# A change to a kernel

A Trainium2 kernel in Tile for eight cores. Each change is traced through the code before it is run; then its result is given, and at the end why.

## The inputs

From the reference program:

~~~python
kernel_name = 'mk_adaln_d1_jaxref_r4_4d9074'
~~~

The reference program's inputs, by name, type and shape, before any split over the cores:

~~~text
L0_attn_x: bfloat16 [4, 1024, 256]
L0_attn_Wq: bfloat16 [256, 256]
L0_attn_Wv: bfloat16 [256, 256]
L0_attn_Wo: bfloat16 [256, 256]
L0_attn_Wg: bfloat16 [256, 256]
L0_attn_beta: bfloat16 [16]
L0_attn_ln_gamma: bfloat16 [256]
L0_attn_ln_beta: bfloat16 [256]
L0_ffn_Wg: bfloat16 [256, 8]
L0_ffn_bg: bfloat16 [8]
L0_ffn_W1: bfloat16 [8, 256, 1024]
L0_ffn_b1: bfloat16 [8, 1024]
L0_ffn_W2: bfloat16 [8, 1024, 256]
L0_ffn_b2: bfloat16 [8, 256]
L0_c: bfloat16 [4, 256]
L0_wmod: bfloat16 [256, 1536]
~~~

## The kernel

This version passes the check below.

~~~python
import numpy as np
import concourse.bass as bass
from concourse import mybir
from concourse.kernels.custom_comms.operand import get_peer_info
from concourse.libnrt import PhysicalAddress, logical_to_physical_core_id
BF = mybir.dt.bfloat16
F32 = mybir.dt.float32
I32 = mybir.dt.int32
U32 = mybir.dt.uint32
I16 = mybir.dt.int16
ALU = mybir.AluOpType
ACT = mybir.ActivationFunctionType
AX = mybir.AxisListType
D = 256
NT = 4
E = 8
FF = 1024
N0 = 160
NR = N0 - 128
BS = 64
NOV = 1
NBX = 12
W = E * N0
BIG = 512.0
CAP = 1229.0
GROUPS = [list(range(8))]
PIECES = ((0, 1), (2, 3))
def _rank_pa(arm, r):
    phys = logical_to_physical_core_id(arm.logical - arm.logical % 8 + r, arm.node_id_4)
    return PhysicalAddress.from_phys(phys, node_id=arm.node_id_4)
def input_shard_spec():
    return {
        "L0_attn_x": (("core_a", "core_b"), None, None),
        "L0_c": (("core_a", "core_b"), None),
    }
def _consts():
    import ml_dtypes
    p = np.arange(128)
    ident = np.eye(128)
    ut = (p[:, None] < p[None, :]).astype(np.float64)
    ones = np.ones((128, 128))
    cd = np.eye(128) - 1.0 / 256
    co = np.full((128, 128), -1.0 / 256)
    ranku = ut + BIG * np.eye(128)
    base = np.concatenate([ident, ut, ones, cd, co, ranku], 1).astype(ml_dtypes.bfloat16)
    core = np.zeros((8, 128, 32 + 128), np.float32)
    for c in range(8):
        for j in range(2):
            for h in range(16):
                core[c, :, j * 16 + h] = (j * 8 + p // 16 == h) * (c % 2)
        for r in range(8):
            core[c, r, 32:] = 1.0 if r < c else 0.0
    small = np.zeros((128, 48), np.float32)
    small[:, 0:8] = np.arange(8)
    small[:, 8:16] = N0 + 64.0 * np.arange(8)
    small[:, 16:28] = np.arange(NBX)
    small[:, 28:32] = p[:, None] // 32 == np.arange(4)
    return base, core, small
def kernel(tc, ins, outs):
    nc = tc.nc
    V, S, G, T = nc.vector, nc.scalar, nc.gpsimd, nc.tensor
    base_np, core_np, small_np = _consts()
    base_d = nc.inline_tensor(base_np, name="cbase")
    core_d = nc.inline_tensor(core_np, name="ccore")
    small_d = nc.inline_tensor(small_np, name="csmall")
    x_in = ins["L0_attn_x"]
    pid = nc.sync.partition_id()
    half = nc.sync.snap(pid % 2)
    from contextlib import ExitStack
    with ExitStack() as st:
        cp = st.enter_context(tc.tile_pool(name="const", bufs=1))
        wp = st.enter_context(tc.tile_pool(name="work", bufs=3))
        sta = ExitStack()
        ap = sta.enter_context(tc.tile_pool(name="att", bufs=1))
        ps = sta.enter_context(tc.tile_pool(name="ps", bufs=6, space=bass.MemoryType.PSUM))
        psm = sta.enter_context(tc.tile_pool(name="psm", bufs=1, space=bass.MemoryType.PSUM))
        cnt_i = [0]
        cur = [cp]
        def sb(shape, dt=F32, name=None, pool=None):
            pool = pool or cur[0]
            cnt_i[0] += 1
            return pool.tile(shape, dt, name=(name or "t") + str(cnt_i[0]))
        def pst(shape, dt=F32):
            cnt_i[0] += 1
            return ps.tile(shape, dt, tag="g", name="g" + str(cnt_i[0]))
        x_own = sb([128, NT, D], BF, "xo")
        nc.sync.dma_start(out=x_own[:], in_=x_in[0, bass.ds(half * 512, 512), :].rearrange("(i p) d -> p i d", p=128))
        base = sb([128, 768], BF, "base")
        nc.scalar.dma_start(out=base[:], in_=base_d[:, :])
        ident, ut, ones = base[:, 0:128], base[:, 128:256], base[:, 256:384]
        cd, co = base[:, 384:512], base[:, 512:640]
        ranku = base[:, 640:768]
        x_prev = sb([128, NT, D], BF, "xp")
        nc.sync.dma_start(out=x_prev[:], in_=x_in[0, 0:512, :].rearrange("(i p) d -> p i d", p=128))
        ccol = sb([128, 2], BF, "cc")
        nc.scalar.dma_start(out=ccol[:], in_=ins["L0_c"][0, :].rearrange("(k p) -> p k", p=128))
        bet16 = sb([16, 1], BF, "b16")
        nc.scalar.dma_start(out=bet16[:], in_=ins["L0_attn_beta"].rearrange("(p o) -> p o", o=1))
        betc = sb([128, 2], BF, "bc")
        bsrc = ins["L0_attn_beta"]
        for j in range(2):
            nc.scalar.dma_start(
                out=betc[:, j : j + 1],
                in_=bsrc[j * 8 : (j + 1) * 8].rearrange("(h o) -> h o", o=1).unsqueeze(1).to_broadcast([8, 16, 1]),
            )
        cur[0] = ap
        wnat = {}
        for nm in ("Wv", "Wq", "Wg", "Wo"):
            wnat[nm] = sb([128, 2, D], BF, nm)
            nc.sync.dma_start(out=wnat[nm][:], in_=ins["L0_attn_" + nm].rearrange("(k p) d -> p k d", p=128))
        wmod = sb([128, 2, 1536], BF, "wmod")
        nc.sync.dma_start(out=wmod[:], in_=ins["L0_wmod"].rearrange("(k p) d -> p k d", p=128))
        cur[0] = cp
        core = sb([128, 160], F32, "core")
        nc.sync.dma_start(out=core[:], in_=core_d[bass.ds(pid, 1), :, :].rearrange("o p f -> (o p) f"))
        small = sb([128, 48], F32, "small")
        nc.scalar.dma_start(out=small[:], in_=small_d[:, :])
        gbcol = sb([128, 2, 2], BF, "gb")
        nc.scalar.dma_start(out=gbcol[:, 0, :], in_=ins["L0_attn_ln_gamma"].rearrange("(k p) -> p k", p=128))
        nc.scalar.dma_start(out=gbcol[:, 1, :], in_=ins["L0_attn_ln_beta"].rearrange("(k p) -> p k", p=128))
        wr = sb([128, 2, E], BF, "wr")
        nc.scalar.dma_start(out=wr[:], in_=ins["L0_ffn_Wg"].rearrange("(k p) e -> p k e", p=128))
        bg = sb([1, E], BF, "bgr")
        nc.scalar.dma_start(out=bg[:], in_=ins["L0_ffn_bg"].rearrange("(o e) -> o e", o=1))
        b1n = sb([64, 128], BF, "b1n")
        nc.scalar.dma_start(out=b1n[:], in_=ins["L0_ffn_b1"].rearrange("e (f p) -> (e f) p", p=128))
        b2 = sb([8, D], BF, "b2")
        nc.scalar.dma_start(out=b2[:], in_=ins["L0_ffn_b2"][:, :])
        w1 = sb([128, E, 2, FF], BF, "w1")
        w2 = sb([128, E, 8, D], BF, "w2")
        for e in range(E):
            nc.sync.dma_start(out=w1[:, e], in_=ins["L0_ffn_W1"][e].rearrange("(k p) f -> p k f", p=128))
            nc.sync.dma_start(out=w2[:, e], in_=ins["L0_ffn_W2"][e].rearrange("(k p) f -> p k f", p=128))
        iota = sb([128, N0 + BS], I16, "iota")
        G.iota(iota[:], [[1, N0 + BS]], base=int(BIG), channel_multiplier=0)
        mhalf = sb([128, 8], F32, "mh")
        G.memset(mhalf[:], -0.5)
        onesf = sb([128, 512], F32, "onesf")
        G.memset(onesf[:], 1.0)
        def rstd_of(var_ap, n):
            ve = sb([128, n], F32, "ve")
            V.tensor_scalar(out=ve[:], in0=var_ap, scalar1=1e-5, scalar2=None, op0=ALU.add)
            r = sb([128, n], F32, "rs")
            G.tensor_tensor(out=r[:], in0=ve[:], in1=mhalf[:, 0:n], op=ALU.pow)
            return r
        def layernorm(xs, outdt=BF):
            stt = sb([128, NT, 6], F32, "st")
            mv = sb([128, NT, 2], F32, "mv")
            for i in range(NT):
                V.bn_stats(out=stt[:, i, :], in_=xs[:, i, :])
                V.bn_aggr(out=mv[:, i, :], in_=stt[:, i, :])
            r = rstd_of(mv[:, :, 1], NT)
            xn = sb([128, NT, D], outdt, "xn")
            for i in range(NT):
                V.tensor_scalar(out=xn[:, i, :], in0=xs[:, i, :], scalar1=mv[:, i, 0:1], scalar2=r[:, i : i + 1], op0=ALU.subtract, op1=ALU.mult)
            return xn
        warm = sb([128, 1], F32, "warm", cp)
        S.activation(out=warm[:], in_=mhalf[:, 0:1], func=ACT.Gelu_apprx_tanh)
        cur[0] = ap
        def tanh(out, in_, scale):
            S.activation(out=out, in_=in_, func=ACT.Tanh, scale=scale)
        tcol = sb([128, 2], F32, "tc")
        tanh(tcol[:], ccol[:], 0.5)
        s2 = sb([128, 2], F32, "s2")
        V.scalar_tensor_tensor(out=s2[:], in0=tcol[:], scalar=1.0, in1=ccol[:], op0=ALU.add, op1=ALU.mult)
        sc = sb([128, 2], BF, "sc")
        V.tensor_scalar(out=sc[:], in0=s2[:], scalar1=0.5, scalar2=None, op0=ALU.mult)
        scb = sb([128, 2, 128], BF, "scb")
        V.tensor_copy(out=scb[:], in_=sc[:].unsqueeze(2).to_broadcast([128, 2, 128]))
        mc_ps = psm.tile([128, 8], F32, name="mc_ps", tag="sm")
        for n, blk in enumerate((0, 1, 2, 3, 6, 7, 8, 9)):
            for k in range(2):
                T.matmul(mc_ps[:, n : n + 1], lhsT=wmod[:, k, blk * 128 : (blk + 1) * 128], rhs=sc[:, k : k + 1], start=(k == 0), stop=(k == 1))
        mcol = sb([128, 8], F32, "mcol", cp)
        V.tensor_copy(out=mcol[:], in_=mc_ps[:])
        for c0 in (2, 6):
            V.tensor_scalar(out=mcol[:, c0 : c0 + 2], in0=mcol[:, c0 : c0 + 2], scalar1=1.0, scalar2=None, op0=ALU.add)
        sa, ca1, sbt, cb1 = mcol[:, 0:2], mcol[:, 2:4], mcol[:, 4:6], mcol[:, 6:8]
        mr_ps = pst([128, 512])
        for n, c0 in enumerate((512, 1280)):
            for k in range(2):
                T.matmul(mr_ps[:, n * 256 : (n + 1) * 256], lhsT=scb[:, k, :], rhs=wmod[:, k, c0 : c0 + 256], start=(k == 0), stop=(k == 1))
        sgn = sb([128, 512], F32, "sgn")
        V.tensor_scalar(out=sgn[:], in0=mr_ps[:], scalar1=0.0, scalar2=2.0, op0=ALU.is_ge, op1=ALU.mult)
        V.tensor_scalar(out=sgn[:], in0=sgn[:], scalar1=-1.0, scalar2=None, op0=ALU.add)
        grow = sb([128, 512], F32, "grow", cp)
        V.tensor_tensor(out=grow[:], in0=sgn[:], in1=mr_ps[:], op=ALU.mult)
        V.scalar_tensor_tensor(out=grow[:], in0=grow[:], scalar=0.25, in1=sgn[:], op0=ALU.max, op1=ALU.mult)
        garow = sb([128, D], F32, "garow")
        V.tensor_scalar(out=garow[:], in0=grow[:, 0:256], scalar1=0.5, scalar2=None, op0=ALU.mult)
        gbrow = grow[:, 256:512]
        lamc = sb([128, 2], F32, "lamc")
        tanh(lamc[:], betc[:], 0.5)
        V.tensor_scalar(out=lamc[:], in0=lamc[:], scalar1=0.5, scalar2=0.5, op0=ALU.mult, op1=ALU.add)
        lam16 = sb([16, 1], F32, "l16")
        tanh(lam16[:], bet16[:], 0.5)
        V.tensor_scalar(out=lam16[:], in0=lam16[:], scalar1=0.5, scalar2=0.5, op0=ALU.mult, op1=ALU.add)
        pw = sb([16, 512], F32, "pw")
        V.memset(pw[:, 0:1], 1.0)
        V.tensor_tensor_scan(out=pw[:, 1:512], data0=lam16[:].to_broadcast([16, 511]), data1=onesf[0:16, 1:512], initial=1.0, op0=ALU.mult, op1=ALU.mult)
        pwr = sb([16, 512], BF, "pwr")
        V.tensor_copy(out=pwr[:], in_=pw[:, ::-1])
        wt_ps = pst([128, NT, 16], BF)
        for i in range(NT):
            T.transpose(wt_ps[:, i, :], pwr[:, i * 128 : (i + 1) * 128], ident[0:16, 0:16])
        wt = sb([128, NT, 16], BF, "wt")
        V.tensor_copy(out=wt[:], in_=wt_ps[:])
        wT = {}
        for nm in ("Wv", "Wq", "Wg"):
            wT[nm] = sb([128, 2, D], BF, nm + "T")
            tp = pst([128, 2, D], BF)
            for k in range(2):
                for m in range(2):
                    T.transpose(tp[:, k, m * 128 : (m + 1) * 128], wnat[nm][:, m, k * 128 : (k + 1) * 128], ident)
            S.copy(out=wT[nm][:], in_=tp[:])
        wogb = sb([128, 2, 2, D], BF, "wogb")
        tp = pst([128, 2, D], BF)
        for k in range(2):
            for m in range(2):
                T.transpose(tp[:, k, m * 128 : (m + 1) * 128], wnat["Wo"][:, m, k * 128 : (k + 1) * 128], ident)
        for w in range(2):
            for k in range(2):
                V.scalar_tensor_tensor(out=wogb[:, w, k, :], in0=tp[:, k, :], scalar=gbcol[:, w, k : k + 1], in1=garow[:], op0=ALU.mult, op1=ALU.mult)
        xn = layernorm(x_own)
        def transpose_rows(xn_, scale, bias):
            hT_ = sb([128, 2, 512], BF, "hT")
            for k in range(2):
                tp_ = pst([128, 512], BF)
                for i in range(NT):
                    T.transpose(tp_[:, i * 128 : (i + 1) * 128], xn_[:, i, k * 128 : (k + 1) * 128], ident)
                if k == 0:
                    S.activation(out=hT_[:, k, :], in_=tp_[:], func=ACT.Identity, scale=scale[:, k : k + 1], bias=bias[:, k : k + 1])
                else:
                    V.tensor_scalar(out=hT_[:, k, :], in0=tp_[:], scalar1=scale[:, k : k + 1], scalar2=bias[:, k : k + 1], op0=ALU.mult, op1=ALU.add)
            return hT_
        hT = transpose_rows(xn, ca1, sa)
        xpn = layernorm(x_prev)
        hp_ps = psm.tile([128, 48], F32, name="hp_ps", tag="sm")
        for k in range(2):
            for i in range(NT):
                T.matmul(hp_ps[:, k * 16 : (k + 1) * 16], lhsT=xpn[:, i, k * 128 : (k + 1) * 128], rhs=wt[:, i, :], start=(i == 0), stop=(i == NT - 1))
        for i in range(NT):
            T.matmul(hp_ps[:, 32:48], lhsT=ones, rhs=wt[:, i, :], start=(i == 0), stop=(i == NT - 1))
        wsum = sb([128, 16], F32, "wsum")
        V.tensor_copy(out=wsum[:], in_=hp_ps[:, 32:48])
        hp = sb([128, 2, 16], BF, "hp")
        for k in range(2):
            saw = sb([128, 16], F32, "saw")
            V.tensor_scalar(out=saw[:], in0=wsum[:], scalar1=sa[:, k : k + 1], scalar2=None, op0=ALU.mult)
            V.scalar_tensor_tensor(out=hp[:, k, :], in0=hp_ps[:, k * 16 : (k + 1) * 16], scalar=ca1[:, k : k + 1], in1=saw[:], op0=ALU.mult, op1=ALU.add)
        cv_ps = psm.tile([128, 2, 16], F32, name="cv_ps", tag="sm")
        for j in range(2):
            for k in range(2):
                T.matmul(cv_ps[:, j, :], lhsT=wT["Wv"][:, k, j * 128 : (j + 1) * 128], rhs=hp[:, k, :], start=(k == 0), stop=(k == 1))
        carry = sb([128, 2], F32, "carry")
        cvm = sb([128, 2, 16], F32, "cvm")
        V.tensor_tensor(out=cvm[:], in0=cv_ps[:], in1=core[:, 0:32].rearrange("p (j h) -> p j h", j=2), op=ALU.mult)
        V.tensor_reduce(out=carry[:], in_=cvm[:], op=ALU.add, axis=AX.X)
        def proj(nm, j):
            o = pst([128, 512])
            for k in range(2):
                T.matmul(o[:], lhsT=wT[nm][:, k, j * 128 : (j + 1) * 128], rhs=hT[:, k, :], start=(k == 0), stop=(k == 1))
            return o
        state = sb([128, 2, 512], F32, "state")
        y = sb([128, 2, 512], BF, "y")
        gate = sb([128, 2, 512], BF, "gate")
        for j in range(2):
            v_ps = proj("Wv", j)
            V.tensor_tensor_scan(out=state[:, j, :], data0=lamc[:, j : j + 1].to_broadcast([128, 512]), data1=v_ps[:], initial=carry[:, j : j + 1], op0=ALU.mult, op1=ALU.add)
            g_ps = proj("Wg", j)
            th = wp.tile([128, 512], F32, name="th")
            tanh(th[:], g_ps[:], 0.5)
            V.scalar_tensor_tensor(out=gate[:, j, :], in0=th[:], scalar=1.0, in1=g_ps[:], op0=ALU.add, op1=ALU.mult)
            q_ps = proj("Wq", j)
            V.tensor_tensor(out=y[:, j, :], in0=state[:, j, :], in1=q_ps[:], op=ALU.mult)
        z = sb([128, 2, 512], BF, "z")
        yc2 = sb([128, 2, 512], BF, "yc2")
        for j in range(2):
            yc = pst([128, 512])
            for k in range(2):
                T.matmul(yc[:], lhsT=(cd if k == j else co), rhs=y[:, k, :], start=(k == 0), stop=(k == 1))
            S.activation(out=yc2[:, j, :], in_=yc[:], func=ACT.Square)
            V.tensor_tensor(out=z[:, j, :], in0=gate[:, j, :], in1=yc[:], op=ALU.mult)
        onecol = sb([128, 1], BF, "onec")
        G.memset(onecol[:], 1.0 / 256)
        var_ps = psm.tile([128, NT], F32, name="var_ps", tag="sm")
        for i in range(NT):
            for k in range(2):
                T.matmul(var_ps[:, i : i + 1], lhsT=yc2[:, k, i * 128 : (i + 1) * 128], rhs=onecol[:], start=(k == 0), stop=(k == 1))
        r2 = rstd_of(var_ps[:], NT)
        x1 = sb([128, NT, D], F32, "x1", cp)
        for i in range(NT):
            cps = pst([128, D])
            T.matmul(cps[:], lhsT=ident, rhs=x_own[:, i, :], start=True, stop=False)
            for k in range(2):
                T.matmul(cps[:], lhsT=gate[:, k, i * 128 : (i + 1) * 128], rhs=wogb[:, 1, k, :], start=False, stop=(k == 1))
            csb = wp.tile([128, D], F32, name="csb")
            S.copy(out=csb[:], in_=cps[:])
            aps = pst([128, D])
            for k in range(2):
                T.matmul(aps[:], lhsT=z[:, k, i * 128 : (i + 1) * 128], rhs=wogb[:, 0, k, :], start=(k == 0), stop=(k == 1))
            V.scalar_tensor_tensor(out=x1[:, i, :], in0=aps[:], scalar=r2[:, i : i + 1], in1=csb[:], op0=ALU.mult, op1=ALU.add)
        cur[0] = cp
        xn2 = layernorm(x1)
        h2T = transpose_rows(xn2, cb1, sbt)
        lg_ps = psm.tile([128, NT, E], F32, name="lg_ps", tag="sm")
        for i in range(NT):
            for k in range(2):
                T.matmul(lg_ps[:, i, :], lhsT=h2T[:, k, i * 128 : (i + 1) * 128], rhs=wr[:, k, :], start=(k == 0), stop=False)
            T.matmul(lg_ps[:, i, :], lhsT=ones[0:1, :], rhs=bg[:], start=False, stop=True)
        lg = sb([128, NT, E], F32, "lg")
        V.tensor_copy(out=lg[:], in_=lg_ps[:])
        mx = sb([128, NT, 8], F32, "mx")
        mi = sb([128, NT, 8], U32, "mi")
        for i in range(NT):
            V.max_with_indices(out_max=mx[:, i, :], out_indices=mi[:, i, :], in_=lg[:, i, :])
        mif = sb([128, NT, 2], F32, "mif")
        V.tensor_copy(out=mif[:], in_=mi[:, :, 0:2])
        dlt = sb([128, NT], F32, "dlt")
        V.tensor_tensor(out=dlt[:], in0=mx[:, :, 1], in1=mx[:, :, 0], op=ALU.subtract)
        tg = sb([128, NT], F32, "tg")
        tanh(tg[:], dlt[:], 0.5)
        gk = sb([128, NT, 2], F32, "gk")
        V.tensor_scalar(out=gk[:, :, 0], in0=tg[:], scalar1=-0.5, scalar2=0.5, op0=ALU.mult, op1=ALU.add)
        V.tensor_scalar(out=gk[:, :, 1], in0=tg[:], scalar1=0.5, scalar2=0.5, op0=ALU.mult, op1=ALU.add)
        oh = sb([128, NT, 2, E], BF, "oh")
        io8 = small[:, 0:8].unsqueeze(1).to_broadcast([128, NT * 2, E])
        V.tensor_tensor(out=oh[:].rearrange("p i k e -> p (i k) e"), in0=mif[:].rearrange("p i k -> p (i k)").unsqueeze(2).to_broadcast([128, NT * 2, E]), in1=io8, op=ALU.is_equal)
        sel = sb([128, NT, E], BF, "sel")
        V.tensor_tensor(out=sel[:], in0=oh[:, :, 0, :], in1=oh[:, :, 1, :], op=ALU.add)
        re_ps = psm.tile([128, NT + 1, E], F32, name="re_ps", tag="sm2")
        for i in range(NT):
            for j in range(i + 1):
                T.matmul(re_ps[:, i, :], lhsT=(ranku if j == i else ones), rhs=sel[:, j, :], start=(j == 0), stop=(j == i))
        for j in range(NT):
            T.matmul(re_ps[:, NT, :], lhsT=ones, rhs=sel[:, j, :], start=(j == 0), stop=(j == NT - 1))
        rank = sb([128, NT + 1, E], F32, "rank")
        V.tensor_copy(out=rank[:], in_=re_ps[:])
        n8 = rank[:, NT, :]
        tot_ps = psm.tile([128, 16], F32, name="tot_ps", tag="sm")
        for i in range(NT):
            T.matmul(tot_ps[:], lhsT=ones, rhs=oh[:, i].rearrange("p k e -> p (k e)"), start=(i == 0), stop=(i == NT - 1))
        tot = sb([128, 16], F32, "tot")
        S.copy(out=tot[:], in_=tot_ps[:])
        sta.close()
        pacc = st.enter_context(tc.tile_pool(name="pacc", bufs=1, space=bass.MemoryType.PSUM))
        pg = st.enter_context(tc.tile_pool(name="pg", bufs=1, space=bass.MemoryType.PSUM))
        ph = st.enter_context(tc.tile_pool(name="ph", bufs=2, space=bass.MemoryType.PSUM))
        py = st.enter_context(tc.tile_pool(name="py", bufs=2, space=bass.MemoryType.PSUM))
        pq = st.enter_context(tc.tile_pool(name="pq", bufs=1, space=bass.MemoryType.PSUM))
        xgp = st.enter_context(tc.tile_pool(name="xgp", bufs=4))
        htp = st.enter_context(tc.tile_pool(name="htp", bufs=5))
        allc = sb([8, 16], F32, "allc")
        with tc.collective(replica_groups=GROUPS, shared_outs=[allc[:]], sems=1) as cc:
            (recv,) = cc.sems
            inc_ = cc.remote_dma_broadcast_einops(allc[:], tot[0:1, :], remote_sem=recv, repeat="R p f -> S (R p) f")
            cc.wait_inc(recv, inc_, acquire=[allc[:]])
        Ps = {}
        Pr = sb([128, NT, E * NR], BF, "Pr")
        Po = sb([128, NT, (NOV + 1) * BS], BF, "Po")
        hts = {}
        hto = sb([128, 8, (NOV + 1) * BS], BF, "hto")
        b1c = sb([128, E, 8], F32, "b1c")
        b1p = pq.tile([128, 64], BF, name="b1p", tag="ct")
        T.transpose(b1p[:], b1n[:], ident[0:64, 0:64])
        V.tensor_copy(out=b1c[:].rearrange("p e f -> p (e f)"), in_=b1p[:])
        def build(e):
            Ps[e] = xgp.tile([128, NT, N0], BF, name="P")
            for i in range(NT):
                eng = G if i == 3 and e > 1 else V
                eng.tensor_scalar(out=Ps[e][:, i, :], in0=iota[:, 0:N0], scalar1=rank[:, i, e : e + 1], scalar2=None, op0=ALU.is_equal)
        def gather(pv, n):
            gp = pg.tile([128, 2, N0], F32, name="gp")
            for k in range(2):
                for i in range(NT):
                    T.matmul(gp[:, k, 0:n], lhsT=xn2[:, i, k * 128 : (k + 1) * 128], rhs=pv(i), start=(i == 0), stop=(i == NT - 1))
            xg = xgp.tile([128, 2, N0], BF, name="xg")
            for k in range(2):
                V.tensor_scalar(out=xg[:, k, 0:n], in0=gp[:, k, 0:n], scalar1=cb1[:, k : k + 1], scalar2=sbt[:, k : k + 1], op0=ALU.mult, op1=ALU.add)
            return xg
        def up(xg, n, w, bias, out):
            for f in range(8):
                if f % 3 == 0:
                    h_ps = ph.tile([128, 3, N0], F32, name="h_ps")
                for k in range(2):
                    T.matmul(h_ps[:, f % 3, 0:n], lhsT=w(k, f), rhs=xg[:, k, 0:n], start=(k == 0), stop=(k == 1))
                S.activation(out=out(f), in_=h_ps[:, f % 3, 0:n], func=ACT.Gelu_apprx_tanh, bias=bias(f))
        for e in range(2):
            build(e)
        xgs = {0: gather(lambda i: Ps[0][:, i, :], N0)}
        nreg = [None]
        ex, inc = sb([128, E], F32, "ex"), sb([128, E], F32, "inc")
        eji = sb([128, NBX + 1], I32, "eji")
        oe = sb([128, NBX, E], F32, "oe")
        w1o = sb([128, NOV, 2, FF], BF, "w1o")
        w2o = sb([128, NOV, 8, D], BF, "w2o")
        rx = sb([128, NT, E], F32, "rx")
        oc = sb([128, NT, NOV + 1], F32, "oc")
        b1o = sb([128, NOV + 1, 8], F32, "b1o")
        def oregs():
            cmpn = sb([128, E, 8], F32, "cmpn")
            V.tensor_tensor(out=cmpn[:], in0=n8.unsqueeze(2).to_broadcast([128, E, 8]), in1=small[:, 8:16].unsqueeze(1).to_broadcast([128, E, 8]), op=ALU.is_gt)
            nb = sb([128, E], F32, "nb")
            V.tensor_reduce(out=nb[:], in_=cmpn[:], op=ALU.add, axis=AX.X)
            V.tensor_tensor_scan(out=inc[:], data0=onesf[:, 0:8], data1=nb[:], initial=0.0, op0=ALU.mult, op1=ALU.add)
            V.tensor_tensor(out=ex[:], in0=inc[:], in1=nb[:], op=ALU.subtract)
            jio = small[:, 16 : 16 + NBX].unsqueeze(2).to_broadcast([128, NBX, E])
            le = sb([128, NBX, E], F32, "le")
            V.tensor_tensor(out=le[:], in0=inc[:].unsqueeze(1).to_broadcast([128, NBX, E]), in1=jio, op=ALU.is_le)
            ej = sb([128, NBX], F32, "ej")
            V.tensor_reduce(out=ej[:], in_=le[:], op=ALU.add, axis=AX.X)
            V.tensor_scalar(out=eji[:, 0:NBX], in0=ej[:], scalar1=7.0, scalar2=None, op0=ALU.min)
            V.tensor_copy(out=eji[:, NBX : NBX + 1], in_=inc[:, 7:8])
            V.tensor_tensor(out=oe[:], in0=ex[:].unsqueeze(1).to_broadcast([128, NBX, E]), in1=jio, op=ALU.is_le)
            V.tensor_tensor(out=oe[:], in0=oe[:], in1=le[:], op=ALU.subtract)
            for j in range(NOV):
                er = nc.sync.value_load(eji[0:1, j : j + 1], min_val=0, max_val=7)
                nc.sync.dma_start(out=w1o[:, j], in_=ins["L0_ffn_W1"][bass.ds(er, 1), :, :].rearrange("o (k p) f -> p (o k) f", p=128))
                nc.sync.dma_start(out=w2o[:, j], in_=ins["L0_ffn_W2"][bass.ds(er, 1), :, :].rearrange("o (k p) f -> p (o k) f", p=128))
            ex64 = sb([128, E], F32, "ex64")
            V.tensor_scalar(out=ex64[:], in0=ex[:], scalar1=64.0, scalar2=None, op0=ALU.mult)
            V.tensor_tensor(out=rx[:], in0=rank[:, 0:NT, :], in1=ex64[:].unsqueeze(1).to_broadcast([128, NT, E]), op=ALU.add)
            nreg[0] = nc.values_load(eji[0:1, NBX : NBX + 1], min_val=0, max_val=NBX)
        def bsl(j):
            j = min(j, NOV)
            return slice(j * BS, (j + 1) * BS)
        def oprep(j, onehot, rows_):
            t1 = wp.tile([128, NT, E], F32, name="t1")
            V.tensor_tensor(out=t1[:], in0=rows_, in1=onehot.unsqueeze(1).to_broadcast([128, NT, E]), op=ALU.mult)
            V.tensor_reduce(out=oc[:, :, j], in_=t1[:], op=ALU.add, axis=AX.X)
            if j < NOV:
                V.tensor_scalar(out=oc[:, :, j], in0=oc[:, :, j], scalar1=-64.0 * j, scalar2=None, op0=ALU.add)
            t2 = wp.tile([128, 8, E], F32, name="t2")
            V.tensor_tensor(out=t2[:], in0=b1c[:].rearrange("p e f -> p f e"), in1=onehot.unsqueeze(1).to_broadcast([128, 8, E]), op=ALU.mult)
            V.tensor_reduce(out=b1o[:, j, :], in_=t2[:], op=ALU.add, axis=AX.X)
            for i in range(NT):
                V.tensor_scalar(out=Po[:, i, bsl(j)], in0=iota[:, N0 : N0 + BS], scalar1=oc[:, i, j : j + 1], scalar2=None, op0=ALU.is_equal)
        acc_ps = pacc.tile([128, NT, D], F32, name="acc_ps", tag="acc")
        Gt = sb([128, NT, E], BF, "Gt")
        b2g = sb([8, D], BF, "b2g")
        G.tensor_tensor(out=b2g[:], in0=b2[:], in1=gbrow[0:8, :], op=ALU.mult)
        def capacity():
            cu_ps = pq.tile([128, NT + 1, 16], F32, name="cu_ps", tag="ct")
            def ohr(i):
                return oh[:, i, :, :].rearrange("p k e -> p (k e)")
            for i in range(NT):
                for j in range(i + 1):
                    T.matmul(cu_ps[:, i, :], lhsT=(ut if j == i else ones), rhs=ohr(j), start=(j == 0), stop=False)
                T.matmul(cu_ps[:, i, :], lhsT=core[0:8, 32:160], rhs=allc[:], start=False, stop=False)
                T.matmul(cu_ps[:, i, 8:16], lhsT=onesf[0:8, 0:128], rhs=allc[:, 0:8], start=False, stop=True)
            pm = sb([128, NT * 2, E], F32, "pm")
            V.tensor_tensor(out=pm[:].rearrange("p (i k) e -> p i (k e)", k=2), in0=cu_ps[:, 0:NT, :], in1=oh[:].rearrange("p i k e -> p i (k e)"), op=ALU.mult)
            pos = sb([128, NT * 2], F32, "pos")
            V.tensor_reduce(out=pos[:], in_=pm[:], op=ALU.add, axis=AX.X)
            gkk = sb([128, NT * 2], F32, "gkk")
            V.scalar_tensor_tensor(out=gkk[:], in0=pos[:], scalar=CAP, in1=gk[:].rearrange("p i k -> p (i k)"), op0=ALU.is_lt, op1=ALU.mult)
            ohg = sb([128, NT, 2, E], F32, "ohg")
            V.tensor_tensor(out=ohg[:].rearrange("p i k e -> p (i k) e"), in0=oh[:].rearrange("p i k e -> p (i k) e"), in1=gkk[:].unsqueeze(2).to_broadcast([128, NT * 2, E]), op=ALU.mult)
            V.tensor_tensor(out=Gt[:], in0=ohg[:, :, 0, :], in1=ohg[:, :, 1, :], op=ALU.add)
            gT_ps = pq.tile([8, 512], BF, name="gT_ps", tag="ct")
            for i in range(NT):
                T.transpose(gT_ps[:, i * 128 : (i + 1) * 128], Gt[:, i, :], ident)
            gT = sb([8, 512], BF, "gT")
            V.tensor_copy(out=gT[:], in_=gT_ps[:])
            for i in range(NT):
                T.matmul(acc_ps[:, i, :], lhsT=gT[:, i * 128 : (i + 1) * 128], rhs=b2g[:], start=(i % 2 == 0), stop=False, skip_group_check=True)
        def ctile(pv, n):
            ct_ps = pq.tile([128, 512], BF, name="ct_ps", tag="ct")
            for i in range(NT):
                T.transpose(ct_ps[0:n, i * 128 : (i + 1) * 128], pv(i), ident)
            ct = wp.tile([128, 512], BF, name="ct")
            V.tensor_copy(out=ct[0:n, :], in_=ct_ps[0:n, :])
            return ct
        def combine(ct, n, y):
            for i in range(NT):
                T.matmul(acc_ps[:, i, :], lhsT=ct[0:n, i * 128 : (i + 1) * 128], rhs=y[0:n, :], start=False, stop=False, skip_group_check=True)
        def rows(e):
            yp = py.tile([128, 264], F32, name="yp")
            for i in range(NT):
                T.matmul(yp[:, 256:257], lhsT=Ps[e][:, i, 0:128], rhs=Gt[:, i, e : e + 1], start=(i == 0), stop=(i == NT - 1))
            gs = wp.tile([128, 1], F32, name="gs")
            V.tensor_copy(out=gs[:], in_=yp[:, 256:257])
            for f in range(8):
                T.matmul(yp[:, 0:256], lhsT=hts[e][:, f, 0:128], rhs=w2[:, e, f, :], start=(f == 0), stop=(f == 7))
            y = wp.tile([128, D], BF, name="ye")
            V.scalar_tensor_tensor(out=y[:], in0=yp[:, 0:256], scalar=gs[:], in1=gbrow, op0=ALU.mult, op1=ALU.mult)
            return y
        def cols(parts, n, gate):
            yt_ps = py.tile([128, 264], F32, name="yp")
            c = 0
            for h_, w_, w in parts:
                for m in range(2):
                    for f in range(8):
                        T.matmul(yt_ps[:, m * 128 + c : m * 128 + c + w_], lhsT=w(f, m), rhs=h_(f), start=(f == 0), stop=(f == 7))
                c += w_
            gs = gate(yt_ps)
            yt = wp.tile([128, 2, 128], BF, name="yt")
            V.tensor_copy(out=yt[:, :, 0:c], in_=yt_ps[:, 0:256].rearrange("p (m c) -> p m c", m=2)[:, :, 0:c])
            yr_ps = pq.tile([128, D], BF, name="yr_ps", tag="ct")
            for m in range(2):
                T.transpose(yr_ps[0:c, m * 128 : (m + 1) * 128], yt[:, m, 0:c], ident)
            y = wp.tile([128, D], BF, name="ye")
            V.scalar_tensor_tensor(out=y[0:c, :], in0=yr_ps[0:c, :], scalar=gs[0:c, :], in1=gbrow[0:c, :], op0=ALU.mult, op1=ALU.mult)
            return y
        def obl_up(j, w1f):
            xg_ = gather(lambda i: Po[:, i, bsl(j)], BS)
            up(xg_, BS, lambda k, f: w1f(j, k, f), lambda f: b1o[:, j, f : f + 1], lambda f: hto[:, f, bsl(j)])
        def obl_down(grp, w2f):
            n = BS * len(grp)
            c0 = min(grp[0], NOV) * BS
            ct = ctile(lambda i: Po[:, i, c0 : c0 + n], n)
            parts = [(lambda f, j=j: hto[:, f, bsl(j)], BS, lambda f, m, j=j: w2f(j, f, m)) for j in grp]
            def gate(ps_):
                gv = ps_[0:n, 256:264]
                for i in range(NT):
                    T.matmul(gv, lhsT=Po[:, i, c0 : c0 + n], rhs=Gt[:, i, :], start=(i == 0), stop=(i == NT - 1))
                gs = wp.tile([128, 1], F32, name="gs")
                gm = wp.tile([128, E], F32, name="gm")
                for q, j in enumerate(grp):
                    r = slice(q * BS, (q + 1) * BS)
                    V.scalar_tensor_tensor(out=gm[r, :], in0=ps_[r, 256:264], scalar=1.0, in1=oe[r, j, :], op0=ALU.mult, op1=ALU.mult, accum_out=gs[r, :])
                return gs
            combine(ct, n, cols(parts, n, gate))
        def rem_down(g):
            es = range(4 * g, 4 * g + 4)
            ct = ctile(lambda i: Pr[:, i, g * 128 : (g + 1) * 128], 128)
            parts = [(lambda f, x=x: hts[x][:, f, 128:N0], NR, lambda f, m, x=x: w2[:, x, f, m * 128 : (m + 1) * 128]) for x in es]
            def gate(ps_):
                for i in range(NT):
                    T.matmul(ps_[:, 256:260], lhsT=Pr[:, i, g * 128 : (g + 1) * 128], rhs=Gt[:, i, 4 * g : 4 * g + 4], start=(i == 0), stop=(i == NT - 1))
                gs = wp.tile([128, 1], F32, name="gs")
                gm = wp.tile([128, E], F32, name="gm")
                V.scalar_tensor_tensor(out=gm[:, 0:4], in0=ps_[:, 256:260], scalar=1.0, in1=small[:, 28:32], op0=ALU.mult, op1=ALU.mult, accum_out=gs[:])
                return gs
            combine(ct, 128, cols(parts, 128, gate))
        def w1s(j, k, f):
            return w1o[:, j, k, f * 128 : (f + 1) * 128]
        def w2s(j, f, m):
            return w2o[:, j, f, m * 128 : (m + 1) * 128]
        def main_up(e):
            hts[e] = htp.tile([128, 8, N0], BF, name="ht")
            up(xgs.pop(e), N0, lambda k, f: w1[:, e, k, f * 128 : (f + 1) * 128], lambda f: b1c[:, e, f : f + 1], lambda f: hts[e][:, f, :])
        def main_down(e):
            G.tensor_copy(out=Pr[:, :, e * NR : (e + 1) * NR], in_=Ps[e][:, :, 128:N0])
            ct = ctile(lambda i: Ps[e][:, i, 0:128], 128)
            combine(ct, 128, rows(e))
        for e in range(E):
            if e + 2 < E:
                build(e + 2)
            if e + 1 < E:
                xgs[e + 1] = gather(lambda i: Ps[e + 1][:, i, :], N0)
            main_up(e)
            if e == 0:
                capacity()
                oregs()
            if e == 2:
                for j in range(NOV):
                    oprep(j, oe[:, j, :], rx[:])
            if e >= 1:
                main_down(e - 1)
            if e in (4,):
                obl_up(e - 4, w1s)
            if e == 5:
                rem_down(0)
            if e == 6:
                obl_down([0], w2s)
        main_down(7)
        rem_down(1)
        with tc.If(nreg[0] > NOV):
            exj, incj, rxj = sb([128, E], F32, "exj"), sb([128, E], F32, "incj"), sb([128, NT, E], F32, "rxj")
            V.tensor_scalar(out=exj[:], in0=ex[:], scalar1=float(NOV), scalar2=None, op0=ALU.subtract)
            V.tensor_scalar(out=incj[:], in0=inc[:], scalar1=float(NOV), scalar2=None, op0=ALU.subtract)
            V.tensor_scalar(out=rxj[:], in0=rx[:], scalar1=64.0 * NOV, scalar2=None, op0=ALU.subtract)
            with tc.For_i(0, nreg[0] - NOV):
                lej = wp.tile([128, E], F32, name="lej")
                V.tensor_scalar(out=lej[:], in0=incj[:], scalar1=0.0, scalar2=None, op0=ALU.is_le)
                ejf = wp.tile([128, 1], F32, name="ejf")
                V.tensor_reduce(out=ejf[:], in_=lej[:], op=ALU.add, axis=AX.X)
                ejx = wp.tile([128, 1], I32, name="ejx")
                V.tensor_scalar(out=ejx[:], in0=ejf[:], scalar1=7.0, scalar2=None, op0=ALU.min)
                V.scalar_tensor_tensor(out=oe[:, NOV, :], in0=exj[:], scalar=0.0, in1=lej[:], op0=ALU.is_le, op1=ALU.subtract)
                oprep(NOV, oe[:, NOV, :], rxj[:])
                for t_, d_ in ((exj, 1.0), (incj, 1.0), (rxj, 64.0)):
                    V.tensor_scalar(out=t_[:], in0=t_[:], scalar1=d_, scalar2=None, op0=ALU.subtract)
                er = T.value_load(ejx[0:1, 0:1], min_val=0, max_val=7)
                obl_up(NOV, lambda j, k, f: w1[:, bass.ds(er, 1), k, f * 128 : (f + 1) * 128].rearrange("p o f -> p (o f)"))
                obl_down([NOV], lambda j, f, m: w2[:, bass.ds(er, 1), f, m * 128 : (m + 1) * 128].rearrange("p o f -> p (o f)"))
        mine = sb([128, NT * D], BF, "mine")
        for i in range(NT):
            V.tensor_tensor(out=mine[:, i * D : (i + 1) * D], in0=acc_ps[:, i, :], in1=x1[:, i, :], op=ALU.add)
        every = sb([128, len(PIECES), 8, NT * D // len(PIECES)], BF, "every")
        out_v = outs[0].rearrange("b (h i p) d -> p i (b h) d", h=2, i=NT, p=128)
        with tc.collective(replica_groups=GROUPS, shared_outs=[every[:]], sems=len(PIECES)) as cc:
            for arm in tc.SwitchCoreId([mybir.EngineType.Pool, mybir.EngineType.SP, mybir.EngineType.Activation]):
                r = arm.logical % 8
                if r:
                    pa = _rank_pa(arm, 0)
                    mask = get_peer_info(arm.pa, pa).peer_dma_mask
                    for q, ii in enumerate(PIECES):
                        i0, i1 = ii[0], ii[-1] + 1
                        cc.remote_dma(
                            every[:, q, r, :],
                            mine[:, i0 * D : i1 * D],
                            remote_sem=cc.sems[q],
                            pid=pa.pnc,
                            routing_id=pa.rid,
                            dma_engine_mask=mask,
                        )
                else:
                    cc.wait_entry_barrier(synchronizes=[every[:]])
                    got = sum(get_peer_info(_rank_pa(arm, x), arm.pa).peer_dma_mask.bit_count() for x in range(1, 8))
                    for i in range(NT):
                        nc.sync.dma_start(out=out_v[:, i, 0, :], in_=mine[:, i * D : (i + 1) * D])
                    for q, ii in enumerate(PIECES):
                        cc.wait_inc(cc.sems[q], got, acquire=[every[:, q]])
                        for n, i in enumerate(ii):
                            eng = nc.sync if n % 2 == 0 else nc.scalar
                            eng.dma_start(out=out_v[:, i, 1:8, :], in_=every[:, q, 1:8, n * D : (n + 1) * D])
~~~

## The check

Each version is built for the chip and then run in the instruction-level simulator with its race detector on. The run must end, and the outputs must be finite and agree with the reference within bounds. A version can fail by a data race, a semaphore race, a deadlock, NaN or inf, wrong values, a read of memory that it has not written, or a refusal by the build. The simulator fills memory that was never written with NaN and refuses most reads of bytes that still belong to an earlier tile. Tile gives a tile its slot at its first write; tiles of one tag take their slots in the order in which the code first writes them, while other ready work may be reordered; a deadlock over slots is found when the kernel is built. The race detector takes semaphore waits and drains, with what follows from them, as order. Queue order serves between TensorE's matmuls and transposes, except in the row-tile case below; on another engine it does not order a compute instruction's write after an earlier compute instruction's read, whatever the distance. It also counts as data races, when nothing orders them, two engines on one PSUM bank and 32-partition quadrant, reads included; two matmuls from different row tiles of one tiling mode into one bank and quadrant; and two Pool instructions in which different Q7 cores both read or both write the same 16 partitions, the cores being counted from each operand's start partition. A wait on an engine's compute instruction covers its earlier compute instructions. Most reads of SBUF or PSUM bytes last written under another tensor's name are refused, padding included.

## Change 1, to the kernel above

~~~diff
--- before.py
+++ after.py
@@ -18,7 +18,7 @@
 N0 = 160
 NR = N0 - 128
 BS = 64
-NOV = 1
+NOV = 3
 NBX = 12
 W = E * N0
 BIG = 512.0
@@ -348,7 +348,7 @@
         ph = st.enter_context(tc.tile_pool(name="ph", bufs=2, space=bass.MemoryType.PSUM))
         py = st.enter_context(tc.tile_pool(name="py", bufs=2, space=bass.MemoryType.PSUM))
         pq = st.enter_context(tc.tile_pool(name="pq", bufs=1, space=bass.MemoryType.PSUM))
-        xgp = st.enter_context(tc.tile_pool(name="xgp", bufs=4))
+        xgp = st.enter_context(tc.tile_pool(name="xgp", bufs=5))
         htp = st.enter_context(tc.tile_pool(name="htp", bufs=5))
         allc = sb([8, 16], F32, "allc")
         with tc.collective(replica_groups=GROUPS, shared_outs=[allc[:]], sems=1) as cc:
@@ -369,15 +369,15 @@
             for i in range(NT):
                 eng = G if i == 3 and e > 1 else V
                 eng.tensor_scalar(out=Ps[e][:, i, :], in0=iota[:, 0:N0], scalar1=rank[:, i, e : e + 1], scalar2=None, op0=ALU.is_equal)
-        def gather(pv, n):
+        def gather(key, pv, n):
             gp = pg.tile([128, 2, N0], F32, name="gp")
+            xg = xgp.tile([128, 2, N0], BF, name="xg")
             for k in range(2):
                 for i in range(NT):
                     T.matmul(gp[:, k, 0:n], lhsT=xn2[:, i, k * 128 : (k + 1) * 128], rhs=pv(i), start=(i == 0), stop=(i == NT - 1))
-            xg = xgp.tile([128, 2, N0], BF, name="xg")
-            for k in range(2):
+                    yield
                 V.tensor_scalar(out=xg[:, k, 0:n], in0=gp[:, k, 0:n], scalar1=cb1[:, k : k + 1], scalar2=sbt[:, k : k + 1], op0=ALU.mult, op1=ALU.add)
-            return xg
+            xgs[key] = xg
         def up(xg, n, w, bias, out):
             for f in range(8):
                 if f % 3 == 0:
@@ -385,9 +385,17 @@
                 for k in range(2):
                     T.matmul(h_ps[:, f % 3, 0:n], lhsT=w(k, f), rhs=xg[:, k, 0:n], start=(k == 0), stop=(k == 1))
                 S.activation(out=out(f), in_=h_ps[:, f % 3, 0:n], func=ACT.Gelu_apprx_tanh, bias=bias(f))
+                yield
+        def run(*gens):
+            gens = list(gens)
+            while gens:
+                for g in list(gens):
+                    if next(g, 0) == 0:
+                        gens.remove(g)
+        xgs = {}
         for e in range(2):
             build(e)
-        xgs = {0: gather(lambda i: Ps[0][:, i, :], N0)}
+        run(gather(0, lambda i: Ps[0][:, i, :], N0))
         nreg = [None]
         ex, inc = sb([128, E], F32, "ex"), sb([128, E], F32, "inc")
         eji = sb([128, NBX + 1], I32, "eji")
@@ -440,16 +448,21 @@
         b2g = sb([8, D], BF, "b2g")
         G.tensor_tensor(out=b2g[:], in0=b2[:], in1=gbrow[0:8, :], op=ALU.mult)
         def capacity():
-            cu_ps = pq.tile([128, NT + 1, 16], F32, name="cu_ps", tag="ct")
+            cu_ps = pq.tile([128, NT + 2, 16], F32, name="cu_ps", tag="ct")
             def ohr(i):
                 return oh[:, i, :, :].rearrange("p k e -> p (k e)")
             for i in range(NT):
                 for j in range(i + 1):
-                    T.matmul(cu_ps[:, i, :], lhsT=(ut if j == i else ones), rhs=ohr(j), start=(j == 0), stop=False)
-                T.matmul(cu_ps[:, i, :], lhsT=core[0:8, 32:160], rhs=allc[:], start=False, stop=False)
-                T.matmul(cu_ps[:, i, 8:16], lhsT=onesf[0:8, 0:128], rhs=allc[:, 0:8], start=False, stop=True)
+                    T.matmul(cu_ps[:, i, :], lhsT=(ut if j == i else ones), rhs=ohr(j), start=(j == 0), stop=(j == i))
+            T.matmul(cu_ps[:, NT, :], lhsT=core[0:8, 32:160], rhs=allc[:], start=True, stop=True)
+            T.matmul(cu_ps[:, NT + 1, 0:8], lhsT=onesf[0:8, 0:128], rhs=allc[:, 0:8], start=True, stop=True)
+            off = sb([128, 16], F32, "off")
+            V.tensor_copy(out=off[:], in_=cu_ps[:, NT, :])
+            V.tensor_tensor(out=off[:, 8:16], in0=off[:, 8:16], in1=cu_ps[:, NT + 1, 0:8], op=ALU.add)
+            cu = sb([128, NT, 16], F32, "cu")
+            V.tensor_tensor(out=cu[:], in0=cu_ps[:, 0:NT, :], in1=off[:].unsqueeze(1).to_broadcast([128, NT, 16]), op=ALU.add)
             pm = sb([128, NT * 2, E], F32, "pm")
-            V.tensor_tensor(out=pm[:].rearrange("p (i k) e -> p i (k e)", k=2), in0=cu_ps[:, 0:NT, :], in1=oh[:].rearrange("p i k e -> p i (k e)"), op=ALU.mult)
+            V.tensor_tensor(out=pm[:].rearrange("p (i k) e -> p i (k e)", k=2), in0=cu[:], in1=oh[:].rearrange("p i k e -> p i (k e)"), op=ALU.mult)
             pos = sb([128, NT * 2], F32, "pos")
             V.tensor_reduce(out=pos[:], in_=pm[:], op=ALU.add, axis=AX.X)
             gkk = sb([128, NT * 2], F32, "gkk")
@@ -464,51 +477,65 @@
             V.tensor_copy(out=gT[:], in_=gT_ps[:])
             for i in range(NT):
                 T.matmul(acc_ps[:, i, :], lhsT=gT[:, i * 128 : (i + 1) * 128], rhs=b2g[:], start=(i % 2 == 0), stop=False, skip_group_check=True)
-        def ctile(pv, n):
+        def ctile(pv, n, out):
             ct_ps = pq.tile([128, 512], BF, name="ct_ps", tag="ct")
             for i in range(NT):
                 T.transpose(ct_ps[0:n, i * 128 : (i + 1) * 128], pv(i), ident)
+                if i % 2:
+                    yield
             ct = wp.tile([128, 512], BF, name="ct")
             V.tensor_copy(out=ct[0:n, :], in_=ct_ps[0:n, :])
-            return ct
+            out.append(ct)
         def combine(ct, n, y):
             for i in range(NT):
                 T.matmul(acc_ps[:, i, :], lhsT=ct[0:n, i * 128 : (i + 1) * 128], rhs=y[0:n, :], start=False, stop=False, skip_group_check=True)
-        def rows(e):
+                yield
+        def main_down(e):
+            G.tensor_copy(out=Pr[:, :, e * NR : (e + 1) * NR], in_=Ps[e][:, :, 128:N0])
+            o = []
+            yield from ctile(lambda i: Ps[e][:, i, 0:128], 128, o)
             yp = py.tile([128, 264], F32, name="yp")
             for i in range(NT):
                 T.matmul(yp[:, 256:257], lhsT=Ps[e][:, i, 0:128], rhs=Gt[:, i, e : e + 1], start=(i == 0), stop=(i == NT - 1))
             gs = wp.tile([128, 1], F32, name="gs")
             V.tensor_copy(out=gs[:], in_=yp[:, 256:257])
+            yield
             for f in range(8):
                 T.matmul(yp[:, 0:256], lhsT=hts[e][:, f, 0:128], rhs=w2[:, e, f, :], start=(f == 0), stop=(f == 7))
+                yield
             y = wp.tile([128, D], BF, name="ye")
             V.scalar_tensor_tensor(out=y[:], in0=yp[:, 0:256], scalar=gs[:], in1=gbrow, op0=ALU.mult, op1=ALU.mult)
-            return y
-        def cols(parts, n, gate):
+            yield
+            yield from combine(o[0], 128, y)
+        def cols_down(pv, parts, n, gate):
+            o = []
+            yield from ctile(pv, n, o)
             yt_ps = py.tile([128, 264], F32, name="yp")
+            gs = gate(yt_ps)
+            yield
             c = 0
             for h_, w_, w in parts:
                 for m in range(2):
                     for f in range(8):
                         T.matmul(yt_ps[:, m * 128 + c : m * 128 + c + w_], lhsT=w(f, m), rhs=h_(f), start=(f == 0), stop=(f == 7))
+                        if f % 4 == 3:
+                            yield
                 c += w_
-            gs = gate(yt_ps)
             yt = wp.tile([128, 2, 128], BF, name="yt")
             V.tensor_copy(out=yt[:, :, 0:c], in_=yt_ps[:, 0:256].rearrange("p (m c) -> p m c", m=2)[:, :, 0:c])
+            yield
+            yield
             yr_ps = pq.tile([128, D], BF, name="yr_ps", tag="ct")
             for m in range(2):
                 T.transpose(yr_ps[0:c, m * 128 : (m + 1) * 128], yt[:, m, 0:c], ident)
             y = wp.tile([128, D], BF, name="ye")
             V.scalar_tensor_tensor(out=y[0:c, :], in0=yr_ps[0:c, :], scalar=gs[0:c, :], in1=gbrow[0:c, :], op0=ALU.mult, op1=ALU.mult)
-            return y
-        def obl_up(j, w1f):
-            xg_ = gather(lambda i: Po[:, i, bsl(j)], BS)
-            up(xg_, BS, lambda k, f: w1f(j, k, f), lambda f: b1o[:, j, f : f + 1], lambda f: hto[:, f, bsl(j)])
+            yield
+            yield
+            yield from combine(o[0], n, y)
         def obl_down(grp, w2f):
             n = BS * len(grp)
             c0 = min(grp[0], NOV) * BS
-            ct = ctile(lambda i: Po[:, i, c0 : c0 + n], n)
             parts = [(lambda f, j=j: hto[:, f, bsl(j)], BS, lambda f, m, j=j: w2f(j, f, m)) for j in grp]
             def gate(ps_):
                 gv = ps_[0:n, 256:264]
@@ -520,10 +547,9 @@
                     r = slice(q * BS, (q + 1) * BS)
                     V.scalar_tensor_tensor(out=gm[r, :], in0=ps_[r, 256:264], scalar=1.0, in1=oe[r, j, :], op0=ALU.mult, op1=ALU.mult, accum_out=gs[r, :])
                 return gs
-            combine(ct, n, cols(parts, n, gate))
+            return cols_down(lambda i: Po[:, i, c0 : c0 + n], parts, n, gate)
         def rem_down(g):
             es = range(4 * g, 4 * g + 4)
-            ct = ctile(lambda i: Pr[:, i, g * 128 : (g + 1) * 128], 128)
             parts = [(lambda f, x=x: hts[x][:, f, 128:N0], NR, lambda f, m, x=x: w2[:, x, f, m * 128 : (m + 1) * 128]) for x in es]
             def gate(ps_):
                 for i in range(NT):
@@ -532,40 +558,56 @@
                 gm = wp.tile([128, E], F32, name="gm")
                 V.scalar_tensor_tensor(out=gm[:, 0:4], in0=ps_[:, 256:260], scalar=1.0, in1=small[:, 28:32], op0=ALU.mult, op1=ALU.mult, accum_out=gs[:])
                 return gs
-            combine(ct, 128, cols(parts, 128, gate))
+            return cols_down(lambda i: Pr[:, i, g * 128 : (g + 1) * 128], parts, 128, gate)
         def w1s(j, k, f):
             return w1o[:, j, k, f * 128 : (f + 1) * 128]
         def w2s(j, f, m):
             return w2o[:, j, f, m * 128 : (m + 1) * 128]
         def main_up(e):
             hts[e] = htp.tile([128, 8, N0], BF, name="ht")
-            up(xgs.pop(e), N0, lambda k, f: w1[:, e, k, f * 128 : (f + 1) * 128], lambda f: b1c[:, e, f : f + 1], lambda f: hts[e][:, f, :])
-        def main_down(e):
-            G.tensor_copy(out=Pr[:, :, e * NR : (e + 1) * NR], in_=Ps[e][:, :, 128:N0])
-            ct = ctile(lambda i: Ps[e][:, i, 0:128], 128)
-            combine(ct, 128, rows(e))
-        for e in range(E):
-            if e + 2 < E:
-                build(e + 2)
-            if e + 1 < E:
-                xgs[e + 1] = gather(lambda i: Ps[e + 1][:, i, :], N0)
-            main_up(e)
-            if e == 0:
-                capacity()
-                oregs()
-            if e == 2:
+            return up(xgs.pop(e), N0, lambda k, f: w1[:, e, k, f * 128 : (f + 1) * 128], lambda f: b1c[:, e, f : f + 1], lambda f: hts[e][:, f, :])
+        def o_up(j, w1f):
+            return up(xgs.pop(8 + j), BS, lambda k, f: w1f(j, k, f), lambda f: b1o[:, j, f : f + 1], lambda f: hto[:, f, bsl(j)])
+        def o_gather(j):
+            return gather(8 + j, lambda i: Po[:, i, bsl(j)], BS)
+        units = [0, 1, 2, 3, 4, 8, 5, 9, 6, 10, 7]
+        side = []
+        def pull(n):
+            while n > 0 and side:
+                if next(side[0], 0) == 0:
+                    side.pop(0)
+                else:
+                    n -= 1
+        for u_i, u in enumerate(units):
+            if u < 6:
+                build(u + 2)
+            if u == 2:
                 for j in range(NOV):
                     oprep(j, oe[:, j, :], rx[:])
-            if e >= 1:
-                main_down(e - 1)
-            if e in (4,):
-                obl_up(e - 4, w1s)
-            if e == 5:
-                rem_down(0)
-            if e == 6:
-                obl_down([0], w2s)
-        main_down(7)
-        rem_down(1)
+            nxt = units[u_i + 1] if u_i + 1 < len(units) else None
+            g = iter(())
+            if nxt is not None:
+                g = o_gather(nxt - 8) if nxt >= 8 else gather(nxt, lambda i: Ps[nxt][:, i, :], N0)
+            uu = main_up(u) if u < 8 else o_up(u - 8, w1s)
+            for f in range(8):
+                next(uu)
+                next(g, 0)
+                pull(3 if u < 8 else 1)
+            run(g)
+            if u == 0:
+                capacity()
+            if u == 1:
+                oregs()
+            if u < 7:
+                side.append(main_down(u))
+            if u == 5:
+                side.append(rem_down(0))
+            if u == 9:
+                side.append(obl_down([0, 1], w2s))
+            if u == 10:
+                side.append(obl_down([2], w2s))
+        pull(1000)
+        run(rem_down(1), main_down(7))
         with tc.If(nreg[0] > NOV):
             exj, incj, rxj = sb([128, E], F32, "exj"), sb([128, E], F32, "incj"), sb([128, NT, E], F32, "rxj")
             V.tensor_scalar(out=exj[:], in0=ex[:], scalar1=float(NOV), scalar2=None, op0=ALU.subtract)
@@ -583,8 +625,9 @@
                 for t_, d_ in ((exj, 1.0), (incj, 1.0), (rxj, 64.0)):
                     V.tensor_scalar(out=t_[:], in0=t_[:], scalar1=d_, scalar2=None, op0=ALU.subtract)
                 er = T.value_load(ejx[0:1, 0:1], min_val=0, max_val=7)
-                obl_up(NOV, lambda j, k, f: w1[:, bass.ds(er, 1), k, f * 128 : (f + 1) * 128].rearrange("p o f -> p (o f)"))
-                obl_down([NOV], lambda j, f, m: w2[:, bass.ds(er, 1), f, m * 128 : (m + 1) * 128].rearrange("p o f -> p (o f)"))
+                run(o_gather(NOV))
+                run(o_up(NOV, lambda j, k, f: w1[:, bass.ds(er, 1), k, f * 128 : (f + 1) * 128].rearrange("p o f -> p (o f)")))
+                run(obl_down([NOV], lambda j, f, m: w2[:, bass.ds(er, 1), f, m * 128 : (m + 1) * 128].rearrange("p o f -> p (o f)")))
         mine = sb([128, NT * D], BF, "mine")
         for i in range(NT):
             V.tensor_tensor(out=mine[:, i * D : (i + 1) * D], in0=acc_ps[:, i, :], in1=x1[:, i, :], op=ALU.add)
~~~

### Trace

1. The diff, hunk by hunk.
 - `NOV` 1→3 grows `w1o`, `w2o`, `Po`, `hto`, `b1o` and `oc`, and adds register loads in `oregs`.
 - `xgp` bufs go 4→5 (tags `P`, `xg`).
 - `gather` and `up` become generators; `run` is new; `xgs` is filled by key.
 - `capacity` uses six 16-column rows of `cu_ps`, and `off` and `cu` are new SBUF tiles.
 - `ctile`, `combine`, `main_down` and `cols_down` become generators, and the gate now comes before the down matmuls.
 - `obl_down` and `rem_down` return generators.
 - The main loop runs over `units` with a `side` queue; the tail is `run(rem_down(1), main_down(7))`.
 - The dynamic loop wraps its three calls in `run`.

2. Space. `w1o` and `w2o` each go from 4096 to 12288 bytes per partition, `Po` 1024→2048 and `hto` 2048→4096. One more `P` (1280) and `xg` (640) bring the growth to about 21 KiB. Among the large holders are `w1`+`w2` 65536, `every` 16384, `w1o`+`w2o` 24576, `htp` 12800 and `xgp` 9600. With the other tiles this stays below about 208 KiB.

3. Indices with NOV=3. `bsl` gives 0:64, 64:128, 128:192, and 192:256 for the dynamic block; `Po` has 4·64=256 columns and `hto` 256. `obl_down([0,1])` has n=128, c0=0; `obl_down([2])` has c0=128, n=64. All are in bounds. `eji[:, 0:3]` is written before the three `value_load` calls.

4. Generator counts. `up` yields eight times, once after each activation, so eight `next(uu)` emit all of it. `gather` has eight yields, and the last `tensor_scalar` and `xgs[key] = xg` come on the ninth step, which `run(g)` supplies. Could `next(g, 0) == 0` mistake a yield for the end? A bare yield gives None, which is not 0. The late-bound `nxt` does not change before `run(g)` ends. Every `xgs.pop` finds its key.

5. `capacity`. Row `NT` and columns 0:8 of row `NT + 1` are written with `start=True`, each a closed group. Clearing the bank's bits does not clear data in rows 0:4, as the Trainium skill's PSUM page says, and those groups are finished. Each V instruction here takes one PSUM input; the other operand is SBUF `off` or `oh`. `off` is fully written by the copy before columns 8:16 are updated. Sums match the old ones: columns 8:16 get both remote terms.

6. `Po`, `oe` and `rx` order. `oregs` runs after unit 1, `oprep` at unit 2, and the gather for key 8 during unit 4. Writers come first.

7. Slots of `ht` (5). `hts[5]` needs the slot of `hts[0]`, last read by `rem_down(0)`, which now stands behind `main_down(5)` in `side`. Is there a cycle? `main_down(5)` takes one `yp` for its gate matmul (which needs only `Ps[5]` and `Gt`) and holds it until `hts[5]` exists. `py` has two slots, so `rem_down(0)` takes the other. Its `ct_ps` follows that of `main_down(5)`, which is released by a copy needing no `hts`. The `ye` of `rem_down(0)` must follow that of `main_down(5)`, but the reads of `hts[0]` come before `ye`. No cycle appears.

8. Slots of `P` (5). `build(7)` at unit 5 needs the slot of `Ps[2]`. Each ordinary unit pulls 24 steps and `main_down` has 2+1+8+1+4=16 yields, so `main_down(2)` is emitted in unit 3. Unit 8 pulls 8 steps of `main_down(4)`, and unit 5 pulls the rest. No shortage.

9. Who writes `Pr`, and when? `rem_down(g)` reads `Pr[:, i, g * 128 : (g + 1) * 128]`, that is experts 4g..4g+3, NR=32 columns each. The only writer is the first line of `main_down(e)`: `G.tensor_copy(out=Pr[:, :, e * NR : (e + 1) * NR], ...)`. It now runs only at the generator's first `next`.
 - g=0: `main_down(0)` to `main_down(3)` were pulled in units 1 to 4, and `rem_down(0)` is appended after unit 5. Columns 0:128 are written first.
 - g=1: columns 128:256 need experts 4, 5, 6 and 7. Experts 4 to 6 are emitted by `pull(1000)` at the latest. Expert 7's columns are 224:256.

10. The tail by hand. `if u < 7: side.append(main_down(u))` leaves 7 out, so nothing in `side` writes 224:256. Then `run(rem_down(1), main_down(7))` steps its list in order. The first `next` goes to `rem_down(1)`: `cols_down` enters `ctile`, and the transposes for i=0 and i=1 read `Pr[:, 0, 128:256]` and `Pr[:, 1, 128:256]`, then the odd i yields. Only afterwards does the first `next` of `main_down(7)` emit the copy into columns 224:256.

11. Could Tile turn this round? Its dependencies follow traced order. The transposes traced before the copy become readers that the later write must wait for; they get no edge from it. Even if the copy could run early, the traced order makes it wait. Transposes i=2 and i=3, and the gate matmuls, come in the second and later steps, after the copy, and are safe. The old code called `main_down(7)` to its end before `rem_down(1)`, which supplied the missing order.

12. What stands in those bytes? `Pr` has one slot, is never memset, and no other line writes columns 224:256 of rows 0 and 1. The two transposes therefore read never-written memory: NaN filling, or bytes of an earlier tile if the slot lands on some. NaN would go through `ct_ps` into `ct` and by `combine` into `acc_ps`, so the bad read comes before any bad output.

13. The rest of the tail. The two generators share the one-slot `ct` tag: the tile of `main_down(7)` waits for the first to be released. The first tile's remaining transposes and its copy need nothing from the second, so ready work can go ahead. Both `yp` slots are available. The dynamic loop calls its parts in sequence, with `Po` and `b1o` written by `oprep` before they are read.

14. Weighing. Slots, space, shapes and capacity arithmetic close. The read of `Pr[:, 0:2, 224:256]` before its only write is certain on every schedule and every core. The forecast is a failure by reading memory not yet written; NaN in the results is the follow-on form of the same fault.

Verdict before the run: it reads memory that it has not written, or goes out of bounds (chance of passing: 4 in 100).

### Result

The version produced NaN or inf.

~~~text
concourse.bass_interp.WorkerFailure: Worker process crashed during simulation: 1 (exit code 1), 2 (exit code 1), 3 (exit code 1), 4 (exit code 1), 5 (exit code 1), 6 (exit code 1), 7 (exit code 1), 8 (exit code 1)
Worker 1 raised bass_rust.NonfiniteError: ct_ps_1597 has 8192 nan elements, 12.5%
(The other workers' errors are in this exception's `raised`, and on stderr.)
~~~

## Trying a fix

Steps 9 to 12 found this fault. The 8192 NaN elements of `ct_ps_1597` are 32 partitions (columns 224:256 of `Pr`, transposed) times 256 columns (i=0 and 1), 12.5% of 128 x 512. The repair must trace `main_down(7)`'s copy first.

~~~diff
--- before.py
+++ after.py
@@ -608,5 +608,5 @@
                 side.append(obl_down([2], w2s))
         pull(1000)
-        run(rem_down(1), main_down(7))
+        run(main_down(7), rem_down(1))
         with tc.If(nreg[0] > NOV):
             exj, incj, rxj = sb([128, E], F32, "exj"), sb([128, E], F32, "incj"), sb([128, NT, E], F32, "rxj")
~~~

The first step now emits the copy into `Pr[:, :, 224:256]`, so every transpose and gate matmul of `rem_down(1)` follows it. The interleaving stays. Both generators still share the single `ct` slot; the earlier tile's remaining transposes and copy depend on nothing of `rem_down(1)`, and `py` has two slots. The remaining risk is a race or wrong values that the crash hid in the tail or the late `side` entries; the rest of the trace closes, so passing is likely. Chance of passing: 85 in 100.

The patched version passed the check.

The pass confirms the cause and shows no second fault behind the NaN; the patched version was not run on a chip. Swapping the two generators cures the fault: it makes the missing wait, and on the one `ct` slot that the two share it turns the order round, so that `rem_down(1)` now waits for `main_down(7)` there. The interleaving and the rest of the change stay. Issuing expert 7's copy just before `run` would serve too.

## Why change 1 failed

The deciding rule, from the code and from Tile's tracking, is that dependencies follow traced order, and a generator's lines are traced only when it is stepped. In the kernel before the change, `main_down(7)` ran whole before `rem_down(1)`.

The chip is harmed too (not run): those transposes would read whatever SBUF holds, and not expert 7's one-hot. `combine` multiplies this into `acc_ps`, which comes out wrong where expert 7 has rows past 128, and NaN if the leftover bytes hold NaN or infinity.

The trace in hindsight. Steps 9 to 11 decided it and hold. False as to form: step 14, "a failure by reading memory not yet written"; the read went through and the check stopped at NaN elements. Of the two contents that step 12 left open, the NaN count bears out the filling. False in a detail without effect: step 5, "Each V instruction here takes one PSUM input"; the multiply into `pm` now reads `cu` and `oh`, both in SBUF. Recounted and sound: 16 yields of `main_down`, at most 24 and 8 steps pulled per unit, and the growth near 21 KiB. The patched version keeps the slots of `P` and `ht` as traced in steps 7 and 8, and it passed.

To carry over. When straight-line calls become generators, find for each buffer the step at which its writer is first emitted, and compare it with the step of the reader that is interleaved before it, the last iteration included.
